# A change to a kernel

A Trainium2 kernel in raw Bass. Each change is traced through the code before it is run; then its result is given, and at the end why.

## The inputs

The reference program's inputs, by name, type and shape:

~~~text
x: float32 [2, 64, 1024]
ctx_4096: float32 [2, 1024, 1024]
L0_xattn_x1_scale: float32 [1]
L0_xattn_x1_zp: float32 [1]
L0_xattn_x2_scale: float32 [1]
L0_xattn_x2_zp: float32 [1]
L0_attn_wq: float32 [1024, 1024]
L0_attn_bq: float32 [1024]
L0_attn_wk: float32 [1024, 256]
L0_attn_bk: float32 [256]
L0_attn_wv: float32 [1024, 256]
L0_attn_bv: float32 [256]
L0_ffn_A: float32 [64, 16, 1024]
L0_ffn_B: float32 [64, 1024, 16]
L0_ffn_Wr: float32 [64, 1024]
L1_xattn_affine_w: float32 [16]
L1_xattn_affine_b: float32 [1]
L1_attn_Wq: float32 [1024, 1024]
L1_attn_Wk: float32 [1024, 256]
L1_attn_Wv: float32 [1024, 256]
L1_attn_Wo: float32 [1024, 1024]
L1_ffn_route_w: float32 [8, 1024]
L1_ffn_A: float32 [8, 16, 1024]
L1_ffn_Bw: float32 [8, 1024, 16]
~~~

## The kernel

This version passes the check below. Parts that the changes do not touch are left out, as marked.

~~~python
from contextlib import ExitStack
import numpy as np
import concourse.bass as bass
from concourse import mybir
F32 = mybir.dt.float32
BF16 = mybir.dt.bfloat16
U32 = mybir.dt.uint32
ALU = mybir.AluOpType
ACT = mybir.ActivationFunctionType
AX = mybir.AxisListType
P = 128
NB = 2
S = 64
D = 1024
KT = D // P
HALF = 512
H, KV, DH = 32, 8, 32
DKV = KV * DH
NPTS = 1024
NN = 16
TILES = NB * NPTS // P
PTP = 64
KROWS = 24
LO, HI = 128, 8
EXPERTS, RANK = 64, 16
EXP1 = 8
SCALING0 = 2.0
QMAX = 255.0
QMID = 128.0
MAGIC = 12582912.0
EPS = 1e-5
ATTN_SCALE = float(1.0 / np.sqrt(np.float32(DH)))
LOWEST = -3.0e38
ONEHOT_AT = {1: 2, 2: 3, 3: 4, 4: 5, 5: 6, 6: 7}
MASKED = -1.0e30
NORM_OF = (0, 1, 2, 4, 5)
C_ID, C_COS, C_SIN, C_MASK, C_IOTA, C_PCOL, C_SELJ, C_SELK = 0, 128, 160, 192, 256, 264, 265, 273
C_ALL = 289
def shape_constants():
# ... lines 40 to 45 left out
    c[:, C_COS:C_COS + DH] = np.tile(np.cos(ang), (1, 2))
# ... lines 47 to 56 left out
def build(nc, A, out):
    with ExitStack() as ctx:
        sems = {}
        def sem(name):
            if name not in sems:
                sems[name] = ctx.enter_context(nc.semaphore(name))
            return sems[name]
        def sb(name, shape, dt=F32):
            return ctx.enter_context(nc.sbuf_tensor(name, shape, dt))
        ring = sb("ring", [P, 4 * 2048])
        arc = sb("arc", [P, 8192])
        ard = sb("ard", [P, 8192])
        are = sb("are", [P, 12288])
# ... lines 70 to 91 left out
        lof = sb("lof", [P, P])
        loT = sb("loT", [P, P], BF16)
        rt = sb("rt", [P, 6 * EXPERTS])
        tbl = bufZ[:, 0:192].rearrange("p (t c) -> p t c", t=3)
        tpart = sb("tpart", [P, 3, 64], BF16)
        wsel = sb("wsel", [P, 24])
        veps = sb("veps", [P, 1])
        bperm = sb("bperm", [P, 2, HALF])
        onesr = bufY[0:1, 1536:1536 + P]
        xout = bufX[:, 0:D]
        ident = cst[:, C_ID:C_ID + P]
        cosb = cst[:, C_COS:C_COS + DH]
        sinb = cst[:, C_SIN:C_SIN + DH]
# ... lines 105 to 109 left out
        dist_ps = ctx.enter_context(nc.psum_tensor("dist_ps", [P, NPTS], F32))
        bank = [dist_ps[:, 0:HALF], dist_ps[:, HALF:NPTS]] + [
            ctx.enter_context(nc.psum_tensor(f"bank{i}", [P, HALF], F32))[:, :] for i in range(2, 8)]
        c2 = arc[:, :].bitcast(BF16).rearrange("p (b k n) -> p b k n", b=NB, k=KT)
        BT = arc[:, :].rearrange("p (c n) -> p c n", c=KT)
        Wo = arc[:, :].rearrange("p (k n) -> p k n", k=KT)
        AT = ard[:, :].rearrange("p (k n) -> p k n", k=KT)
        Wq1 = ard[:, :].rearrange("p (k n) -> p k n", k=KT)
        W0 = are[:, :].rearrange("p (k n) -> p k n", k=KT)
        Wkv1 = are[:, 8192:12288].rearrange("p (k n) -> p k n", k=KT)
        LOb = [are[:, 0:8192].bitcast(BF16), ring[:, :].bitcast(BF16)]
        a1raw = are[:, 8192:9216]
        b1raw = are[:, 9216:10240].rearrange("p (k i r) -> p k i r", k=EXP1, i=8)
        rwraw = are[0:EXP1, 10240:11264]
        wrraw = ard[0:EXPERTS, 0:1024]
        slot = [ring[:, 2048 * i:2048 * i + 2048] for i in range(4)]
# ... lines 126 to 129 left out
        kTt = bufZ[:, 1024:1280].rearrange("p (a m) -> p a m", a=2)
        PT = bufX[:, :].rearrange("p (r c m) -> p r c m", r=4, c=4)
        BT1 = knn_d[:, :]
        gcopy = [bufZ[:, 256 + HALF * i:256 + HALF * (i + 1)] for i in range(2)]
        masked = [bufX[:, HALF * i:HALF * (i + 1)] for i in range(4)]
        knn_L = knn_rows[0:KROWS, 0:NPTS].bitcast(BF16).rearrange("r (b n) -> r b n", b=NB)
        knn_R = knn_rows[0:KROWS, NPTS:2 * NPTS].bitcast(BF16).rearrange("r (b n) -> r b n", b=NB)
# ... lines 137 to 143 left out
        def layer_weights(l):
            if l == 0:
                return (lambda k, h: W0[:, k, h * HALF:(h + 1) * HALF], lambda k: W0[:, k, D:D + DKV],
                        lambda k: W0[:, k, D + DKV:D + 2 * DKV])
            return (lambda k, h: Wq1[:, k, h * HALF:(h + 1) * HALF], lambda k: Wkv1[:, k, 0:DKV],
                    lambda k: Wkv1[:, k, DKV:2 * DKV])
        ctx_v = A["ctx_4096"].rearrange("b (k p) n -> b p k n", p=P)
        out_v = out.rearrange("b s d -> (b s) d")
        xy_scratch = nc.dram_tensor("xy_scratch", (5, 2 * NB, NPTS), BF16, kind="Internal").ap()
        sq_scratch = nc.dram_tensor("sq_scratch", (3, NB, NPTS), BF16, kind="Internal").ap()
        lo_scratch = nc.dram_tensor("lo_scratch", (NB, P, P), BF16, kind="Internal").ap()
        block = ctx.enter_context(nc.Block())
        @block.sync
        def _(sp):
            def load(dst, src, name):
                sp.dma_start(dst, src).then_inc(sem(name), 16)
            for b in range(NB):
                load(pts[:, 0:2, b * NPTS // PTP:(b + 1) * NPTS // PTP],
                     A["ctx_4096"][b, 0:2, :].rearrange("c (p i) -> p c i", p=PTP), "ld_xy")
            def load_ctx(i):
                if i >= 4:
                    sp.wait_ge(sem("c2_ready"), i - 3)
                b, kp = i // 4, i % 4
                load(slot[i % 4].rearrange("p (k n) -> p k n", k=2), ctx_v[b, :, 2 * kp:2 * kp + 2, :], f"ld_ctx{i}")
            load_ctx(0)
            sp.wait_ge(sem("parts_ready"), 3)
            sp.dma_start(xy_scratch.rearrange("t r (p i) -> p (t r) i", p=PTP),
                         xyp.rearrange("p t c (b i) -> p (t c b) i", b=NB)).then_inc(sem("parts_out"), 16)
            sp.dma_start(sq_scratch.rearrange("t r (p i) -> p (t r) i", p=PTP),
                         sqp.rearrange("p t (b i) -> p (t b) i", b=NB)).then_inc(sem("parts_out"), 16)
            load_ctx(1)
            sp.wait_ge(sem("knn_rows_set"), 2)
            sp.wait_ge(sem("parts_out"), 32)
            xy = xy_scratch.rearrange("t (c b) n -> (t c) b n", c=2)
            for r in range(3):
# ... lines 179 to 187 left out
            for i in range(4):
                sp.wait_ge(sem("c2_ready"), 5 + i)
                load(slot[i].rearrange("p (c n) -> p c n", c=2),
                     A["L0_ffn_A"].rearrange("(c k) r d -> (k r) c d", c=KT)[:, 2 * i:2 * i + 2, :], f"ld_a{i}")
            for i in range(4):
                sp.wait_ge(sem("prep_filled"), 4 * i + 4)
                load(slot[i].rearrange("p (k n) -> p k n", k=16),
                     A["L0_ffn_B"].rearrange("k (p i) r -> p k (i r)", i=8)[:, 16 * i:16 * i + 16, :], f"ld_b{i}")
            sp.wait_ge(sem("qkv_done"), 1)
            load(a1raw, A["L1_ffn_A"].rearrange("e r d -> (e r) d"), "ld_f1")
            load(b1raw.rearrange("p k i r -> p k (i r)"), A["L1_ffn_Bw"].rearrange("k (p i) r -> p k (i r)", i=8), "ld_f1")
            load(rwraw, A["L1_ffn_route_w"], "ld_f1")
            sp.wait_ge(sem("h0_filled"), 2)
            load(Wq1, A["L1_attn_Wq"].rearrange("(k p) n -> p k n", p=P), "ld_wq")
            sp.wait_ge(sem("ffn0_filled"), 2)
            load(Wo, A["L1_attn_Wo"].rearrange("(k p) n -> p k n", p=P), "ld_wo")
            sp.wait_ge(sem("f1_filled"), 5)
            load(Wkv1[:, :, 0:DKV], A["L1_attn_Wk"].rearrange("(k p) n -> p k n", p=P), "ld_wk")
            load(Wkv1[:, :, DKV:2 * DKV], A["L1_attn_Wv"].rearrange("(k p) n -> p k n", p=P), "ld_wv")
            sp.wait_ge(sem("out_ready"), 2)
            sp.dma_start(out_v, xout).then_inc(sem("stored"), 16)
            sp.wait_ge(sem("stored"), 16)
        @block.tensor
        def _(pe):
            mm, tp = nc.tensor.matmul, nc.tensor.transpose
            def dist(t):
                b, u, n4 = t // 8, (t // 4) % 2, t % 4
                if t == 0:
                    pe.wait_ge(sem("ld_knn"), 8 * 16)
                if t:
                    pe.wait_ge(sem("dist_free"), t)
                q = knn_L[:, b, :].rearrange("r (u i n) -> r u n i", u=2, n=4)[:, u, n4, :]
                for h in range(2):
                    m = mm(bank[h][:, :], q, knn_R[:, b, h * HALF:(h + 1) * HALF], start=True, stop=True)
                m.then_inc(sem("dist_ready"), 1)
            def transpose_x(n):
                for h in range(2):
                    pe.wait_ge(sem("xn_ready"), 2 * NORM_OF[n] + h + 1)
                    for k in range(4 * h, 4 * h + 4):
                        m = tp(bank[2 + h][:, (k % 4) * P:(k % 4 + 1) * P], xn[:, k * P:(k + 1) * P], ident)
                    m.then_inc(sem("xnT_filled"), 1)
            def prep(g, bk):
                s, j = (g // 4) % 4, g % 4
                if g >= 16:
                    pe.wait_ge(sem("perm_ready"), g - 15)
                elif j == 0:
                    pe.wait_ge(sem(f"ld_a{s}"), 16)
                for q in range(4):
                    if g < 16:
                        k, c = 2 * j + q // 2, q % 2
                        src = slot[s][:, c * D + k * P:c * D + (k + 1) * P]
                    else:
                        src = bperm[:, g % 2, q * P:(q + 1) * P]
                    m = tp(bank[bk][:, q * P:(q + 1) * P], src, ident)
                m.then_inc(sem("prep_filled"), 1)
            def preps(first, n, banks):
                for i in range(n):
                    if i >= len(banks):
                        pe.wait_ge(sem("prep_evac"), first + i - len(banks) + 1)
                    prep(first + i, banks[i % len(banks)])
            def qkv(l, at):
# ... lines 249 to 262 left out
            def transpose_low(b):
                pe.wait_ge(sem("lo_ready"), b + 1)
                tp(bank[7][:, P:2 * P], lof[:, :], ident).then_inc(sem("loT_filled"), 1)
            def attention(l, at, prep_a, prep_b):
                qkv(l, at)
                if prep_a:
                    pe.wait_ge(sem("ld_wr"), 16)
                    for k in range(KT):
                        m = tp(bank[4][:, k * EXPERTS:(k + 1) * EXPERTS], wrraw[:, k * P:(k + 1) * P],
                               ident[0:EXPERTS, 0:EXPERTS])
                    m.then_inc(sem("wrT_filled"), 1)
                    dist(7)
                    preps(*prep_a)
                    pe.wait_ge(sem("prep_evac"), prep_a[0] + prep_a[1])
                pe.wait_ge(sem("rope_done"), 3 * (l + 1))
                for h in range(2):
                    for c in range(4):
                        m = tp(bank[2 + h][:, c * P:(c + 1) * P], bufX[:, (4 * h + c) * P:(4 * h + c + 1) * P], ident)
                    m.then_inc(sem("qT_filled"), 1)
                for a in range(2):
                    m = tp(bank[6][:, a * P:(a + 1) * P], bufX[:, D + a * P:D + (a + 1) * P], ident)
                m.then_inc(sem("kT_filled"), 1)
                pe.wait_ge(sem("qkT_ready"), 3 * (l + 1))
                def scores(r):
                    for a in range(2):
                        for j in range(4):
                            for b in range(NB):
                                m = mm(bank[2 + r][S * b:S * b + S, (4 * a + j) * S:(4 * a + j + 1) * S],
                                       qT[32 * r:32 * r + 32, 4 * a + j, S * b:S * b + S],
                                       kTt[32 * r:32 * r + 32, a, S * b:S * b + S], start=True, stop=True)
                    m.then_inc(sem("scores_filled"), 1)
                def probs_transposed(r):
                    pe.wait_ge(sem("probs_ready"), 4 * l + r + 1)
                    for c in range(4):
                        m = tp(bank[2 + r][:, c * P:(c + 1) * P], bufY[:, r * HALF + c * P:r * HALF + (c + 1) * P], ident)
                    m.then_inc(sem("PT_filled"), 1)
                for r in range(3):
                    scores(r)
                if l == 0:
                    scores(3)
                    dist(8)
                    pe.wait_ge(sem("v_ready"), 4)
                    preps(*prep_b)
                    dist(9)
                    probs_transposed(0)
                    pe.wait_ge(sem("prep_evac"), prep_b[0] + prep_b[1])
                else:
                    probs_transposed(0)
                    scores(3)
                pe.wait_ge(sem("v_ready"), 4 * (l + 1))
                for r in range(4):
                    if r < 3:
                        probs_transposed(r + 1)
                    pe.wait_ge(sem("PT_ready"), 4 * l + r + 1)
                    for c in range(4):
                        g = 4 * (c // 2) + r
                        o = (2 * g + c % 2) * DH
                        for dup in range(2):
                            for b in range(NB):
                                m = mm(bank[6 + dup][S * b:S * b + S, o:o + DH],
                                       PT[S * dup:S * dup + S, r, c, S * b:S * b + S],
                                       vsb[S * dup:S * dup + S, b, g * DH:(g + 1) * DH], start=True, stop=True)
                m.then_inc(sem("attn_filled"), 1)
# ... lines 326 to 354 left out
            for h in range(2):
                for k in range(KT):
                    if k == 2:
                        dist(11 + h)
                    m = mm(bank[4 + h][:, :], xnTk[:, k, :], AT[:, k, h * HALF:(h + 1) * HALF],
                           start=(k == 0), stop=(k == KT - 1))
                m.then_inc(sem("h0_filled"), 1)
            preps(24, 8, (2, 3))
            dist(13)
            pe.wait_ge(sem("prep_evac"), 32)
            pe.wait_ge(sem("hg_ready"), 2)
            for h in range(2):
# ... lines 367 to 369 left out
            pe.wait_ge(sem("hgT_ready"), 2)
            for h in range(2):
                for c in range(KT):
                    if c == 2:
                        dist(14 + h)
                    m = mm(bank[6 + h][:, :], xnTk[:, c, :], BT[:, c, h * HALF:(h + 1) * HALF],
                           start=(c == 0), stop=(c == KT - 1))
                m.then_inc(sem("ffn0_filled"), 1)
            pe.wait_ge(sem("ld_f1"), 48)
            for h in range(2):
                for k in range(4):
                    m = tp(bank[2 + h][:, k * P:(k + 1) * P], a1raw[:, (4 * h + k) * P:(4 * h + k + 1) * P], ident)
                m.then_inc(sem("f1_filled"), 1)
            for h in range(2):
                pe.wait_ge(sem("perm_ready"), 17 + h)
                for i in range(4):
                    m = tp(bank[4 + h][:, i * P:(i + 1) * P], bperm[:, h, i * P:(i + 1) * P], ident)
                m.then_inc(sem("f1_filled"), 1)
            pe.wait_ge(sem("xn_ready"), 8)
            pe.wait_ge(sem("wsel_ready"), 1)
# ... lines 390 to 392 left out
            for k in range(KT):
                m = tp(bank[7][:, k * EXP1:(k + 1) * EXP1], rwraw[:, k * P:(k + 1) * P], ident[0:EXP1, 0:EXP1])
            m.then_inc(sem("f1_filled"), 1)
            pe.wait_ge(sem("f1_evac"), 5)
            transpose_low(1)
            pe.wait_ge(sem("table_ready"), 1)
            for g in range(TILES):
                b = g // 8
                if g % 2 == 0:
                    pe.wait_ge(sem("onehot_ready"), g // 2 + 1)
                if g >= 4:
                    pe.wait_ge(sem("gather_copied") if g % 2 else sem("gather_masked"), g // 2 - 1)
                for kk in range(NN):
                    blk = (g % 8) * NN + kk
# ... lines 407 to 411 left out
            R = bufY[:, 0:D].rearrange("p (u j m) -> p u j m", u=2, j=4)
# ... lines 413 to 421 left out
            for h in range(2):
                for c in range(4):
                    m = tp(bank[2 + h][:, c * P:(c + 1) * P], xn[:, (4 * h + c) * P:(4 * h + c + 1) * P], ident)
                m.then_inc(sem("oT_filled"), 1)
            pe.wait_ge(sem("ld_wo"), 16)
            pe.wait_ge(sem("oT_ready"), 2)
            for h in range(2):
# ... lines 429 to 437 left out
            pe.wait_ge(sem("wh_ready"), 1)
            tp(bank[7][:, 0:P], xn[:, 0:P], ident).then_inc(sem("whT_filled"), 1)
            pe.wait_ge(sem("whT_ready"), 1)
            for h in range(2):
# ... lines 442 to 444 left out
        def _(act):
            cp = nc.scalar.copy
            def scale_ctx(i):
                act.wait_ge(sem(f"ld_ctx{i}"), 16)
                nc.scalar.activation(slot[i % 4], slot[i % 4], ACT.Relu, bias=z2, scale=r2)\
                    .then_inc(sem("ctx_scaled"), 1)
            def permute(g):
                if g < 16:
                    s, j = g // 4, g % 4
                    if j == 0:
                        act.wait_ge(sem(f"ld_b{s}"), 16)
                    src = slot[s].rearrange("p (c k i r) -> p c i k r", c=2, k=8, i=8)[:, j // 2, 4 * (j % 2):4 * (j % 2) + 4]
                else:
                    src = b1raw.rearrange("p k i r -> p i k r")[:, 4 * (g - 16):4 * (g - 16) + 4]
                if g >= 2:
                    act.wait_ge(sem("prep_filled"), 16 + g - 1)
                cp(bperm[:, g % 2, :].rearrange("p (i k r) -> p i k r", i=4, k=8), src).then_inc(sem("perm_ready"), 1)
            def evac_preps(first, n, banks):
                if first >= 16:
                    permute(first - 16)
                    permute(first - 15)
                for i in range(n):
                    g, bk = first + i, banks[i % len(banks)]
                    act.wait_ge(sem("prep_filled"), g + 1)
                    s, j = (g // 4) % 4, g % 4
                    if g < 16:
                        dst = AT[:, 2 * j:2 * j + 2, 256 * s:256 * s + 256]
                        src = bank[bk][:, :].rearrange("p (k n) -> p k n", k=2)
                    else:
                        dst = BT[:, 2 * s + j // 2, (j % 2) * HALF:(j % 2 + 1) * HALF]
                        src = bank[bk][:, :]
                    cp(dst, src).then_inc(sem("prep_evac"), 1)
                    if g >= 16 and i + 2 < n:
                        permute(g - 14)
            def attention(l, prep_a, prep_b):
                if prep_a:
                    act.wait_ge(sem("wrT_filled"), 1)
                    cp(wrT[:, :, :].rearrange("p k e -> p (k e)"), bank[4][:, :]).then_inc(sem("wrT_ready"), 1)
                    evac_preps(*prep_a)
                act.wait_ge(sem("qkv_done"), l + 1)
                for b in range(NB):
                    for dup in range(2):
                        cp(vsb[S * dup:S * dup + S, b, :], bank[7][S * b:S * b + S, 0:DKV]).then_inc(sem("v_ready"), 1)
                for h in range(2):
                    act.wait_ge(sem("qT_filled"), 2 * l + h + 1)
                    cp(bufZ[:, h * HALF:(h + 1) * HALF], bank[2 + h][:, :]).then_inc(sem("qkT_ready"), 1)
                act.wait_ge(sem("kT_filled"), l + 1)
                cp(bufZ[:, D:D + 2 * P], bank[6][:, 0:2 * P]).then_inc(sem("qkT_ready"), 1)
                def exponentials(r):
                    act.wait_ge(sem("scores_shifted"), 4 * l + r + 1)
                    p = bufY[:, r * HALF:(r + 1) * HALF]
                    nc.scalar.activation(p, p, ACT.Exp, scale=ATTN_SCALE).then_inc(sem("probs_ready"), 1)
                def evac_probs(r):
                    act.wait_ge(sem("PT_filled"), 4 * l + r + 1)
                    cp(bufX[:, r * HALF:(r + 1) * HALF], bank[2 + r][:, :]).then_inc(sem("PT_ready"), 1)
                exponentials(0)
                exponentials(1)
                if l == 0:
                    exponentials(2)
                    exponentials(3)
                    evac_preps(*prep_b)
                    for r in range(4):
                        evac_probs(r)
                else:
                    for r in range(2):
                        evac_probs(r)
                        exponentials(2 + r)
                    evac_probs(2)
                    evac_probs(3)
            def load(dst, src, name):
                act.dma_start(dst, src).then_inc(sem(name), 16)
            load(x[:, :], A["x"].rearrange("b s d -> (b s) d"), "ld_x")
            for i, n in enumerate(("L0_xattn_x1_scale", "L0_xattn_x1_zp", "L0_xattn_x2_scale", "L0_xattn_x2_zp")):
# ... lines 518 to 527 left out
            for h in range(2):
                act.wait_ge(sem("xnT_filled"), h + 1)
                for b in range(NB):
                    src = bank[2 + h][:, :].rearrange("p (k m) -> p k m", k=4)[:, :, S * b:S * b + S]
                    cp(c1T[:, 4 * h:4 * h + 4, b, S * b:S * b + S], src).then_inc(sem("xnT_ready"), 1)
            for i in range(2, 8):
                scale_ctx(i)
# ... lines 535 to 541 left out
            def evac_stage(n):
                for h in range(2):
                    act.wait_ge(sem("xnT_filled"), 2 * n + h + 1)
                    cp(xnT[:, h * HALF:(h + 1) * HALF], bank[2 + h][:, :]).then_inc(sem("xnT_ready"), 1)
            evac_stage(1)
            attention(0, (0, 8, (2, 3)), (8, 8, (6, 7)))
            evac_preps(16, 8, (2, 3, 4, 5))
            evac_stage(2)
            act.wait_ge(sem("loT_filled"), 1)
            cp(loT[:, :], bank[7][:, P:2 * P]).then_inc(sem("loT_ready"), 1)
            act.wait_ge(sem("route_top"), 1)
            nc.scalar.activation(rt[:, 256:320], rt[:, 0:64], ACT.Exp, bias=rstd[:, 2:3]).then_inc(sem("route_exp"), 1)
            evac_preps(24, 8, (2, 3))
            for h in range(2):
                act.wait_ge(sem("hgT_filled"), h + 1)
                cp(xnT[:, h * HALF:(h + 1) * HALF], bank[2 + h][:, :]).then_inc(sem("hgT_ready"), 1)
            act.wait_ge(sem("ld_f1"), 48)
            permute(16)
            permute(17)
            act.wait_ge(sem("dist_ready"), TILES)
            for h in range(2):
                act.wait_ge(sem("f1_filled"), h + 1)
                cp(w1T[:, 4 * h:4 * h + 4, EXP1:EXP1 + P], bank[2 + h][:, :].rearrange("p (k n) -> p k n", k=4))\
                    .then_inc(sem("f1_evac"), 1)
            act.wait_ge(sem("tile_done"), TILES)
            for h in range(2):
                act.wait_ge(sem("f1_filled"), h + 3)
                cp(BT1[:, h * HALF:(h + 1) * HALF], bank[4 + h][:, :]).then_inc(sem("f1_evac"), 1)
            act.wait_ge(sem("f1_filled"), 5)
            cp(w1T[:, :, 0:EXP1], bank[7][:, 0:KT * EXP1].rearrange("p (k n) -> p k n", k=KT)).then_inc(sem("f1_evac"), 1)
            act.wait_ge(sem("loT_filled"), 2)
            act.wait_ge(sem("flat_done"), 16)
            cp(loT[:, :], bank[7][:, P:2 * P]).then_inc(sem("loT_ready"), 1)
            for p in range(TILES // 2):
                act.wait_ge(sem("gather_filled"), 2 * p + 2)
                if p >= 2:
                    act.wait_ge(sem("pool_masked"), p - 1)
                cp(gcopy[p % 2], bank[3 + 2 * (p % 2)][:, :]).then_inc(sem("gather_copied"), 1)
            evac_stage(3)
            attention(1, None, None)
            for h in range(2):
                act.wait_ge(sem("oT_filled"), h + 1)
                cp(xnT[:, h * HALF:(h + 1) * HALF], bank[2 + h][:, :]).then_inc(sem("oT_ready"), 1)
            evac_stage(4)
            act.wait_ge(sem("whT_filled"), 1)
            cp(xnTk[:, 0, :], bank[7][:, 0:P]).then_inc(sem("whT_ready"), 1)
        @block.vector
        def _(dve):
            v = nc.vector
            chain = [0]
            def link(ins):
                chain[0] += 1
                ins.then_inc(sem("dve_chain"), 1)
                dve.wait_ge(sem("dve_chain"), chain[0])
            def statistics(h, view=None):
                return v.bn_stats(stats[:, h, :], x[:, h * HALF:(h + 1) * HALF] if view is None else view)
            def normalise(n, meanwhile=None):
                v.bn_aggr(mv[:, :], stats[:, :, :]).then_inc(sem("stats_ready"), 1)
                if meanwhile:
                    meanwhile()
                dve.wait_ge(sem("rstd_ready"), n + 1)
                for h in range(2):
                    c = slice(h * HALF, (h + 1) * HALF)
                    ins = v.tensor_scalar(xn[:, c], x[:, c], mv[:, 0:1], rstd[:, 0:1], ALU.subtract, ALU.mult)
                    if n:
                        ins.then_inc(sem("xn_ready"), 1)
                return ins
            def nearest(t):
                dve.wait_ge(sem("dist_ready"), t + 1)
                link(v.max(v8[:, 0, :], dist_ps[:, :]))
                v.max_index(idx[:, t, 0:8], v8[:, 0, :], dist_ps[:, :])
                v.match_replace(knn_d[:, :], v8[:, 0, :], dist_ps[:, :], LOWEST).then_inc(sem("dist_free"), 1)
            def next_nearest(t):
                dve.wait_ge(sem("dist_free"), t + 1)
                link(v.max(v8[:, 1, :], knn_d[:, :]))
                v.max_index(idx[:, t, 8:16], v8[:, 1, :], knn_d[:, :]).then_inc(sem("tile_done"), 1)
            def neighbours(t):
                nearest(t)
                next_nearest(t)
            def low_parts(b):
                ib = idx[:, 8 * b:8 * b + 8, :].rearrange("p t k -> p (t k)")
                dve.wait_ge(sem("tile_done"), 8 * (b + 1))
                if b:
                    dve.wait_ge(sem("loT_ready"), 1)
                link(v.tensor_scalar(lohi[:, :], ib, LO - 1, None, ALU.bitwise_and))
                v.tensor_copy(lof[:, :], lohi[:, :]).then_inc(sem("lo_ready"), 1)
                dve.wait_ge(sem("lo_ready"), b + 1)
            def high_parts(b):
                ib = idx[:, 8 * b:8 * b + 8, :].rearrange("p t k -> p (t k)")
                link(v.tensor_scalar(lohi[:, :], ib, 7, None, ALU.logical_shift_right))
                link(v.tensor_tensor(hioh[:, P * b:P * b + P, :], lohi[:, :].unsqueeze(2).to_broadcast([P, P, HI]),
                                     iota8.unsqueeze(1).to_broadcast([P, P, HI]), ALU.is_equal))
            def onehot(q):
                b, c = q // 4, q % 4
                dve.wait_ge(sem("lo_bcast"), q + 1)
                a = LOb[b][:, 4096 * c:4096 * c + 4096]
                v.tensor_scalar(a, a, pcol, None, ALU.is_equal).then_inc(sem("onehot_ready"), 1)
            def round_ctx(i):
                dve.wait_ge(sem("ctx_scaled"), i + 1)
                v.tensor_scalar(slot[i % 4], slot[i % 4], QMAX, MAGIC, ALU.min, ALU.add).then_inc(sem("ctx_rounded"), 1)
            def rope(src, lo, g):
                hd, nr = DH // 2, src.shape[1] // (g * DH)
                ps = src.rearrange("p (r j d) -> p r j d", j=g, d=DH)
                flat, prod = bufX[:, lo:lo + nr * g * DH], bufZ[:, lo:lo + nr * g * DH]
                dst = flat.rearrange("p (j r d) -> p r j d", j=g, d=DH)
                a = prod.rearrange("p (j r d) -> p r j d", j=g, d=DH)
                def table(t, w):
                    return t.unsqueeze(1).unsqueeze(1).to_broadcast([P, nr, g, w])
                v.tensor_tensor(a, ps, table(cosb, DH), ALU.mult)
                v.tensor_tensor(dst[:, :, :, 0:hd], ps[:, :, :, hd:DH], table(sinb[:, 0:hd], hd), ALU.mult)
                link(v.tensor_tensor(dst[:, :, :, hd:DH], ps[:, :, :, 0:hd], table(sinb[:, hd:DH], hd), ALU.mult))
                v.tensor_tensor(flat, flat, prod, ALU.add).then_inc(sem("rope_done"), 1)
            def attention(l, mid, late):
                for h in range(2):
                    dve.wait_ge(sem("q_filled"), 2 * l + h + 1)
                    rope(bank[4 + h], h * HALF, 4)
                    for t in mid[h]:
                        neighbours(t)
                dve.wait_ge(sem("k_filled"), l + 1)
                rope(bank[6][:, 0:DKV], D, 1)
                for t in mid[2]:
                    neighbours(t)
                smv = smx[:, :].rearrange("p (a r j) -> p r a j", a=2, r=4)
                sdv = sden[:, :].rearrange("p (a r j) -> p r a j", a=2, r=4)
                for r in range(4):
                    dve.wait_ge(sem("scores_filled"), 4 * l + r + 1)
                    ps = bank[2 + r][:, :].rearrange("p (c m) -> p c m", c=8)
                    pd = bufY[:, r * HALF:(r + 1) * HALF].rearrange("p (c m) -> p c m", c=8)
                    mx = rt[:, 8 * r:8 * r + 8]
                    if l:
                        link(v.tensor_tensor(pd, ps, maskb.unsqueeze(1).to_broadcast([P, 8, S]), ALU.add))
                        ps = pd
                    link(v.tensor_reduce(mx, ps, AX.X, ALU.max))
                    v.tensor_tensor(pd, ps, mx.unsqueeze(2).to_broadcast([P, 8, S]), ALU.subtract)\
                        .then_inc(sem("scores_shifted"), 1)
                if late:
                    neighbours(late[0])
                    low_parts(0)
                    high_parts(0)
                for r in range(4):
                    dve.wait_ge(sem("probs_ready"), 4 * l + r + 1)
                    ins = v.tensor_reduce(sdv[:, r], bufY[:, r * HALF:(r + 1) * HALF].rearrange("p (a j m) -> p a j m", a=2, j=4),
                                          AX.X, ALU.add)
                link(ins)
                link(v.reciprocal(smx[:, :], sden[:, :]))
                for t in late[1:]:
                    neighbours(t)
                dve.wait_ge(sem("attn_filled"), l + 1)
                rd = smx[:, :].rearrange("p (g u) -> p g u", u=2)
                ov = xn[:, :].rearrange("p (g u d) -> p g u d", g=16, u=2)
                for u in range(2):
                    ins = v.tensor_tensor(ov[:, :, u, :], bank[6 + u][:, :].rearrange("p (g d) -> p g d", g=16),
                                          rd[:, :, u].unsqueeze(2).to_broadcast([P, 16, DH]), ALU.mult)
                return ins
            def add_to_x(first, last=False):
                ins = v.tensor_tensor(x[:, :], x[:, :], first, ALU.add)
                link(ins)
# ... lines 699 to 709 left out
            def quantiser():
                dve.wait_ge(sem("ld_scal"), 64)
                v.reciprocal(sc2[:, 0:1], s1).then_inc(sem("scal_ready"), 1)
                v.reciprocal(sc2[:, 1:2], s2).then_inc(sem("scal_ready"), 1)
                v.tensor_scalar(sc2[:, 2:3], z1, -1.0, QMID, ALU.mult, ALU.add).then_inc(sem("scal_ready"), 1)
                v.tensor_scalar(sc2[:, 3:4], z2, -1.0, QMID, ALU.mult, ALU.add).then_inc(sem("scal_ready"), 1)
                v.tensor_tensor(sc2[:, 4:5], s1, s2, ALU.mult).then_inc(sem("scal_ready"), 1)
                dve.wait_ge(sem("scal_ready"), 5)
# ... lines 718 to 779 left out
            for h in range(2):
# ... lines 781 to 783 left out
                v.tensor_tensor(xn[:, h * HALF:(h + 1) * HALF].rearrange("p (e r) -> p e r", r=RANK),
                                bank[4 + h][:, :].rearrange("p (e r) -> p e r", r=RANK),
                                G[:, 32 * h:32 * h + 32].unsqueeze(2).to_broadcast([P, 32, RANK]), ALU.mult)\
                    .then_inc(sem("hg_ready"), 1)
                neighbours(12 + h)
            neighbours(14)
            for h in range(2):
                dve.wait_ge(sem("ffn0_filled"), h + 1)
                xv = x[:, :].rearrange("p (q i) -> p i q", i=8)[:, 4 * h:4 * h + 4, :]
                ins = v.scalar_tensor_tensor(out=xv, in0=bank[6 + h][:, :].rearrange("p (i q) -> p i q", i=4),
                                             scalar=sc2[:, 11:12], in1=xv, op0=ALU.mult, op1=ALU.add)
                link(ins)
                ins = statistics(h, xv)
                if h == 0:
                    neighbours(15)
            link(ins)
            normalise(3)
            low_parts(1)
            dve.wait_ge(sem("table_filled"), 1)
            link(v.tensor_copy(tbl[:, 0, :].rearrange("p (m h) -> p m h", m=8),
                               bank[6][:, 0:64].rearrange("p (h m) -> p m h", m=8)))
            link(v.tensor_copy(tpart[:, 0, :], tbl[:, 0, :]))
            link(v.tensor_tensor(tbl[:, 1, :], tbl[:, 0, :], tpart[:, 0, :], ALU.subtract))
            link(v.tensor_copy(tpart[:, 1, :], tbl[:, 1, :]))
            link(v.tensor_tensor(tbl[:, 2, :], tbl[:, 1, :], tpart[:, 1, :], ALU.subtract))
            v.tensor_copy(tpart[:, 2, :], tbl[:, 2, :]).then_inc(sem("table_ready"), 1)
            onehot(0)
            onehot(1)
            high_parts(1)
            R = bufY[:, 0:D].rearrange("p (u j b m) -> p u b j m", u=2, j=4, b=NB)
            def fold(g):
                b, u, n4 = g // 8, (g // 4) % 2, g % 4
                v.tensor_reduce(R[:, u, b, :, n4 * NN:(n4 + 1) * NN].rearrange("p j k -> p k j"),
                                masked[2 * (g % 2) + g // 2 % 2].rearrange("p (k j h) -> p k j h", k=NN, j=4),
                                AX.X, ALU.add).then_inc(sem("gather_done"), 1)
# ... lines 819 to 858 left out
            v.tensor_tensor(xn[:, 0:P].rearrange("p (e r) -> p e r", r=RANK),
                            bank[6][:, EXP1:EXP1 + P].rearrange("p (e r) -> p e r", r=RANK),
                            rt[:, 16:24].unsqueeze(2).to_broadcast([P, EXP1, RANK]), ALU.mult).then_inc(sem("wh_ready"), 1)
            xo = xout.rearrange("p (q i) -> p i q", i=8)
            for h in range(2):
# ... lines 864 to 868 left out
        def _(pool):
# ... lines 870 to 875 left out
            def power(n):
                pool.wait_ge(sem("stats_ready"), n + 1)
                g.tensor_scalar(veps[:, :], mv[:, 1:2], EPS, None, ALU.add).then_inc(sem("veps_ready"), 1)
                pool.wait_ge(sem("veps_ready"), n + 1)
                g.tensor_tensor(rstd[:, 0:1], veps[:, :], rstd[:, 1:2], ALU.pow).then_inc(sem("rstd_ready"), 1)
            def low_row(b):
                pool.wait_ge(sem("loT_ready"), b + 1)
                pool.wait_ge(sem("qkv_done"), 1) if b == 0 else pool.wait_ge(sem("prep_filled"), 32)
                g.dma_start(lo_scratch[b], loT[:, :]).then_inc(sem("flat_done"), 16)
                pool.wait_ge(sem("flat_done"), 16 * (b + 1))
                g.dma_start(LOb[b][0:1, :], lo_scratch[b].rearrange("p n -> (p n)").unsqueeze(0)).then_inc(sem("row_done"), 16)
            def broadcast_low(q):
                b, c = q // 4, q % 4
                pool.wait_ge(sem("row_done"), 16 * (b + 1))
                a = LOb[b][:, 4096 * c:4096 * c + 4096]
                g.partition_broadcast(a, a[0:1, :], P).then_inc(sem("lo_bcast"), 1)
            power(0)
            for i in range(8):
                pool.wait_ge(sem("ctx_rounded"), i + 1)
                b, kp = i // 4, i % 4
                g.tensor_scalar(c2[:, b, 2 * kp:2 * kp + 2, :].rearrange("p k n -> p (k n)"), slot[i % 4], 1.0,
                                -(MAGIC + QMID), ALU.mult, ALU.add).then_inc(sem("c2_ready"), 1)
            power(1)
            power(2)
            low_row(0)
            for q in range(4):
                broadcast_low(q)
            power(3)
            low_row(1)
            for p in range(TILES // 2):
                gr = 2 * p + 1
                pool.wait_ge(sem("gather_copied"), p + 1)
                if p >= 2:
                    pool.wait_ge(sem("gather_done"), 2 * p - 2)
                g.tensor_tensor(masked[2 + p % 2].rearrange("p (k j h) -> p k j h", k=NN, j=4),
                                gcopy[p % 2].rearrange("p (k j h) -> p k j h", k=NN, j=4),
# ... lines 912 to 917 left out
_INS = ["x", "ctx_4096", "L0_xattn_x1_scale", "L0_xattn_x1_zp", "L0_xattn_x2_scale", "L0_xattn_x2_zp",
# ... lines 919 to 921 left out
def kernel(**inputs):
# ... lines 923 to 926 left out
    for name in _INS + ["consts"]:
        a = shape_constants() if name == "consts" else np.ascontiguousarray(inputs[name])
        arrays[f"in_{name}"] = a
        args[name] = nc.dram_tensor(f"in_{name}", a.shape, mybir.dt.from_np(a.dtype), kind="ExternalInput").ap()
    out = nc.dram_tensor("out", (NB, S, D), F32, kind="ExternalOutput").ap()
# ... lines 932 to 935 left out
~~~

## The check

Each version is built for the chip and then run in the instruction-level simulator with its race detector on. The run must end, and the outputs must be finite and agree with the reference within bounds. A version can fail by a data race, a semaphore race, a deadlock, NaN or inf, wrong values, a read of memory that it has not written, or a refusal by the build. The simulator fills memory that was never written with NaN and refuses most reads of bytes that still belong to an earlier tile.

## Change 1, to the kernel above

~~~diff
--- before.py
+++ after.py
@@ -96,7 +96,7 @@
         tpart = sb("tpart", [P, 3, 64], BF16)
         wsel = sb("wsel", [P, 24])
         veps = sb("veps", [P, 1])
-        bperm = sb("bperm", [P, 2, HALF])
+        bperm = sb("bperm", [P, 2 * HALF])
         onesr = bufY[0:1, 1536:1536 + P]
         xout = bufX[:, 0:D]
         ident = cst[:, C_ID:C_ID + P]
@@ -130,6 +130,7 @@
         kTt = bufZ[:, 1024:1280].rearrange("p (a m) -> p a m", a=2)
         PT = bufX[:, :].rearrange("p (r c m) -> p r c m", r=4, c=4)
         BT1 = knn_d[:, :]
+        permuted = [(are if u < 4 else ring)[:, 1024 * (u % 4):1024 * (u % 4) + 1024] for u in range(8)] + [bperm[:, :]]
         gcopy = [bufZ[:, 256 + HALF * i:256 + HALF * (i + 1)] for i in range(2)]
         masked = [bufX[:, HALF * i:HALF * (i + 1)] for i in range(4)]
         knn_L = knn_rows[0:KROWS, 0:NPTS].bitcast(BF16).rearrange("r (b n) -> r b n", b=NB)
@@ -197,13 +198,22 @@
             load(a1raw, A["L1_ffn_A"].rearrange("e r d -> (e r) d"), "ld_f1")
             load(b1raw.rearrange("p k i r -> p k (i r)"), A["L1_ffn_Bw"].rearrange("k (p i) r -> p k (i r)", i=8), "ld_f1")
             load(rwraw, A["L1_ffn_route_w"], "ld_f1")
+            def low_row(b):
+                sp.wait_ge(sem("loT_ready"), b + 1)
+                sp.dma_start(lo_scratch[b], loT[:, :]).then_inc(sem("flat_done"), 16)
+                sp.wait_ge(sem("flat_done"), 16 * (b + 1))
+                sp.wait_ge(sem("prep_filled"), 24 + 8 * b)
+                load(LOb[b][0:1, :], lo_scratch[b].rearrange("p n -> (p n)").unsqueeze(0), "row_done")
+            low_row(0)
             sp.wait_ge(sem("h0_filled"), 2)
             load(Wq1, A["L1_attn_Wq"].rearrange("(k p) n -> p k n", p=P), "ld_wq")
+            low_row(1)
+            sp.wait_ge(sem("f1_filled"), 3)
+            sp.wait_ge(sem("perm_ready"), 9)
+            load(Wkv1[:, :, 0:DKV], A["L1_attn_Wk"].rearrange("(k p) n -> p k n", p=P), "ld_wk")
+            load(Wkv1[:, :, DKV:2 * DKV], A["L1_attn_Wv"].rearrange("(k p) n -> p k n", p=P), "ld_wv")
             sp.wait_ge(sem("ffn0_filled"), 2)
             load(Wo, A["L1_attn_Wo"].rearrange("(k p) n -> p k n", p=P), "ld_wo")
-            sp.wait_ge(sem("f1_filled"), 5)
-            load(Wkv1[:, :, 0:DKV], A["L1_attn_Wk"].rearrange("(k p) n -> p k n", p=P), "ld_wk")
-            load(Wkv1[:, :, DKV:2 * DKV], A["L1_attn_Wv"].rearrange("(k p) n -> p k n", p=P), "ld_wv")
             sp.wait_ge(sem("out_ready"), 2)
             sp.dma_start(out_v, xout).then_inc(sem("stored"), 16)
             sp.wait_ge(sem("stored"), 16)
@@ -229,7 +239,7 @@
             def prep(g, bk):
                 s, j = (g // 4) % 4, g % 4
                 if g >= 16:
-                    pe.wait_ge(sem("perm_ready"), g - 15)
+                    pe.wait_ge(sem("perm_ready"), (g - 16) // 2 + 1)
                 elif j == 0:
                     pe.wait_ge(sem(f"ld_a{s}"), 16)
                 for q in range(4):
@@ -237,7 +247,8 @@
                         k, c = 2 * j + q // 2, q % 2
                         src = slot[s][:, c * D + k * P:c * D + (k + 1) * P]
                     else:
-                        src = bperm[:, g % 2, q * P:(q + 1) * P]
+                        o = (g % 2) * HALF + q * P
+                        src = permuted[(g - 16) // 2][:, o:o + P]
                     m = tp(bank[bk][:, q * P:(q + 1) * P], src, ident)
                 m.then_inc(sem("prep_filled"), 1)
             def preps(first, n, banks):
@@ -359,8 +370,9 @@
                     m = mm(bank[4 + h][:, :], xnTk[:, k, :], AT[:, k, h * HALF:(h + 1) * HALF],
                            start=(k == 0), stop=(k == KT - 1))
                 m.then_inc(sem("h0_filled"), 1)
+            dist(13)
             preps(24, 8, (2, 3))
-            dist(13)
+            dist(14)
             pe.wait_ge(sem("prep_evac"), 32)
             pe.wait_ge(sem("hg_ready"), 2)
             for h in range(2):
@@ -370,20 +382,22 @@
             pe.wait_ge(sem("hgT_ready"), 2)
             for h in range(2):
                 for c in range(KT):
-                    if c == 2:
-                        dist(14 + h)
+                    if h == 0 and c == 3:
+                        dist(15)
                     m = mm(bank[6 + h][:, :], xnTk[:, c, :], BT[:, c, h * HALF:(h + 1) * HALF],
                            start=(c == 0), stop=(c == KT - 1))
                 m.then_inc(sem("ffn0_filled"), 1)
+            pe.wait_ge(sem("lo_ready"), 2)
+            tp(bank[0][:, P:2 * P], lof[:, :], ident).then_inc(sem("loT_filled"), 1)
             pe.wait_ge(sem("ld_f1"), 48)
             for h in range(2):
                 for k in range(4):
                     m = tp(bank[2 + h][:, k * P:(k + 1) * P], a1raw[:, (4 * h + k) * P:(4 * h + k + 1) * P], ident)
                 m.then_inc(sem("f1_filled"), 1)
             for h in range(2):
-                pe.wait_ge(sem("perm_ready"), 17 + h)
+                pe.wait_ge(sem("perm_ready"), 9)
                 for i in range(4):
-                    m = tp(bank[4 + h][:, i * P:(i + 1) * P], bperm[:, h, i * P:(i + 1) * P], ident)
+                    m = tp(bank[4 + h][:, i * P:(i + 1) * P], permuted[8][:, (4 * h + i) * P:(4 * h + i + 1) * P], ident)
                 m.then_inc(sem("f1_filled"), 1)
             pe.wait_ge(sem("xn_ready"), 8)
             pe.wait_ge(sem("wsel_ready"), 1)
@@ -394,7 +408,6 @@
                 m = tp(bank[7][:, k * EXP1:(k + 1) * EXP1], rwraw[:, k * P:(k + 1) * P], ident[0:EXP1, 0:EXP1])
             m.then_inc(sem("f1_filled"), 1)
             pe.wait_ge(sem("f1_evac"), 5)
-            transpose_low(1)
             pe.wait_ge(sem("table_ready"), 1)
             for g in range(TILES):
                 b = g // 8
@@ -448,21 +461,15 @@
                 act.wait_ge(sem(f"ld_ctx{i}"), 16)
                 nc.scalar.activation(slot[i % 4], slot[i % 4], ACT.Relu, bias=z2, scale=r2)\
                     .then_inc(sem("ctx_scaled"), 1)
-            def permute(g):
-                if g < 16:
-                    s, j = g // 4, g % 4
-                    if j == 0:
-                        act.wait_ge(sem(f"ld_b{s}"), 16)
-                    src = slot[s].rearrange("p (c k i r) -> p c i k r", c=2, k=8, i=8)[:, j // 2, 4 * (j % 2):4 * (j % 2) + 4]
+            def permute(u):
+                if u < 8:
+                    if u % 2 == 0:
+                        act.wait_ge(sem(f"ld_b{u // 2}"), 16)
+                    src = slot[u // 2][:, 1024 * (u % 2):1024 * (u % 2) + 1024].rearrange("p (k i r) -> p i k r", k=8, i=8)
                 else:
-                    src = b1raw.rearrange("p k i r -> p i k r")[:, 4 * (g - 16):4 * (g - 16) + 4]
-                if g >= 2:
-                    act.wait_ge(sem("prep_filled"), 16 + g - 1)
-                cp(bperm[:, g % 2, :].rearrange("p (i k r) -> p i k r", i=4, k=8), src).then_inc(sem("perm_ready"), 1)
+                    src = b1raw.rearrange("p k i r -> p i k r")
+                cp(permuted[u].rearrange("p (i k r) -> p i k r", i=8, k=8), src).then_inc(sem("perm_ready"), 1)
             def evac_preps(first, n, banks):
-                if first >= 16:
-                    permute(first - 16)
-                    permute(first - 15)
                 for i in range(n):
                     g, bk = first + i, banks[i % len(banks)]
                     act.wait_ge(sem("prep_filled"), g + 1)
@@ -474,8 +481,6 @@
                         dst = BT[:, 2 * s + j // 2, (j % 2) * HALF:(j % 2 + 1) * HALF]
                         src = bank[bk][:, :]
                     cp(dst, src).then_inc(sem("prep_evac"), 1)
-                    if g >= 16 and i + 2 < n:
-                        permute(g - 14)
             def attention(l, prep_a, prep_b):
                 if prep_a:
                     act.wait_ge(sem("wrT_filled"), 1)
@@ -545,19 +550,25 @@
                     cp(xnT[:, h * HALF:(h + 1) * HALF], bank[2 + h][:, :]).then_inc(sem("xnT_ready"), 1)
             evac_stage(1)
             attention(0, (0, 8, (2, 3)), (8, 8, (6, 7)))
+            for u in range(4):
+                permute(u)
             evac_preps(16, 8, (2, 3, 4, 5))
             evac_stage(2)
             act.wait_ge(sem("loT_filled"), 1)
             cp(loT[:, :], bank[7][:, P:2 * P]).then_inc(sem("loT_ready"), 1)
             act.wait_ge(sem("route_top"), 1)
             nc.scalar.activation(rt[:, 256:320], rt[:, 0:64], ACT.Exp, bias=rstd[:, 2:3]).then_inc(sem("route_exp"), 1)
+            for u in range(4, 8):
+                permute(u)
             evac_preps(24, 8, (2, 3))
             for h in range(2):
                 act.wait_ge(sem("hgT_filled"), h + 1)
                 cp(xnT[:, h * HALF:(h + 1) * HALF], bank[2 + h][:, :]).then_inc(sem("hgT_ready"), 1)
             act.wait_ge(sem("ld_f1"), 48)
-            permute(16)
-            permute(17)
+            permute(8)
+            act.wait_ge(sem("loT_filled"), 2)
+            act.wait_ge(sem("flat_done"), 16)
+            cp(loT[:, :], bank[0][:, P:2 * P]).then_inc(sem("loT_ready"), 1)
             act.wait_ge(sem("dist_ready"), TILES)
             for h in range(2):
                 act.wait_ge(sem("f1_filled"), h + 1)
@@ -569,9 +580,6 @@
                 cp(BT1[:, h * HALF:(h + 1) * HALF], bank[4 + h][:, :]).then_inc(sem("f1_evac"), 1)
             act.wait_ge(sem("f1_filled"), 5)
             cp(w1T[:, :, 0:EXP1], bank[7][:, 0:KT * EXP1].rearrange("p (k n) -> p k n", k=KT)).then_inc(sem("f1_evac"), 1)
-            act.wait_ge(sem("loT_filled"), 2)
-            act.wait_ge(sem("flat_done"), 16)
-            cp(loT[:, :], bank[7][:, P:2 * P]).then_inc(sem("loT_ready"), 1)
             for p in range(TILES // 2):
                 act.wait_ge(sem("gather_filled"), 2 * p + 2)
                 if p >= 2:
@@ -787,6 +795,8 @@
                     .then_inc(sem("hg_ready"), 1)
                 neighbours(12 + h)
             neighbours(14)
+            neighbours(15)
+            low_parts(1)
             for h in range(2):
                 dve.wait_ge(sem("ffn0_filled"), h + 1)
                 xv = x[:, :].rearrange("p (q i) -> p i q", i=8)[:, 4 * h:4 * h + 4, :]
@@ -795,10 +805,10 @@
                 link(ins)
                 ins = statistics(h, xv)
                 if h == 0:
-                    neighbours(15)
+                    onehot(0)
+                    high_parts(1)
             link(ins)
             normalise(3)
-            low_parts(1)
             dve.wait_ge(sem("table_filled"), 1)
             link(v.tensor_copy(tbl[:, 0, :].rearrange("p (m h) -> p m h", m=8),
                                bank[6][:, 0:64].rearrange("p (h m) -> p m h", m=8)))
@@ -807,9 +817,7 @@
             link(v.tensor_copy(tpart[:, 1, :], tbl[:, 1, :]))
             link(v.tensor_tensor(tbl[:, 2, :], tbl[:, 1, :], tpart[:, 1, :], ALU.subtract))
             v.tensor_copy(tpart[:, 2, :], tbl[:, 2, :]).then_inc(sem("table_ready"), 1)
-            onehot(0)
             onehot(1)
-            high_parts(1)
             R = bufY[:, 0:D].rearrange("p (u j b m) -> p u b j m", u=2, j=4, b=NB)
             def fold(g):
                 b, u, n4 = g // 8, (g // 4) % 2, g % 4
@@ -878,12 +886,6 @@
                 g.tensor_scalar(veps[:, :], mv[:, 1:2], EPS, None, ALU.add).then_inc(sem("veps_ready"), 1)
                 pool.wait_ge(sem("veps_ready"), n + 1)
                 g.tensor_tensor(rstd[:, 0:1], veps[:, :], rstd[:, 1:2], ALU.pow).then_inc(sem("rstd_ready"), 1)
-            def low_row(b):
-                pool.wait_ge(sem("loT_ready"), b + 1)
-                pool.wait_ge(sem("qkv_done"), 1) if b == 0 else pool.wait_ge(sem("prep_filled"), 32)
-                g.dma_start(lo_scratch[b], loT[:, :]).then_inc(sem("flat_done"), 16)
-                pool.wait_ge(sem("flat_done"), 16 * (b + 1))
-                g.dma_start(LOb[b][0:1, :], lo_scratch[b].rearrange("p n -> (p n)").unsqueeze(0)).then_inc(sem("row_done"), 16)
             def broadcast_low(q):
                 b, c = q // 4, q % 4
                 pool.wait_ge(sem("row_done"), 16 * (b + 1))
@@ -897,11 +899,9 @@
                                 -(MAGIC + QMID), ALU.mult, ALU.add).then_inc(sem("c2_ready"), 1)
             power(1)
             power(2)
-            low_row(0)
             for q in range(4):
                 broadcast_low(q)
             power(3)
-            low_row(1)
             for p in range(TILES // 2):
                 gr = 2 * p + 1
                 pool.wait_ge(sem("gather_copied"), p + 1)
~~~

### Trace

1. The hunks, in diff order:
- `bperm` becomes `[P, 2 * HALF]`, with the same bytes.
- `permuted` is new: u 0..3 lie in `are` 0:4096, u 4..7 in `ring` 0:4096, and u 8 in `bperm`.
- SP gains `low_row(0)` and `low_row(1)`. The `Wkv1` loads move ahead of `Wo`, and their wait changes from `f1_filled` 5 to `f1_filled` 3 plus `perm_ready` 9.
- PE `prep` uses new `perm_ready` counts and sources. `dist(13)`, `dist(14)` and `dist(15)` move. The second low transpose goes to `bank[0][:, P:2 * P]`, and `transpose_low(1)` goes away.
- ACT `permute` works in 1024-column units. The second `loT` copy moves earlier.
- DVE moves `neighbours(15)`, `low_parts(1)`, `onehot(0)` and `high_parts(1)`.
- Pool loses `low_row`.

2. Do the permuted units hold the same data? A slot holds 16 experts × 128 columns. For u=0 the source is `slot[0][:, 0:1024]`, viewed as k=8, i=8, r=16. For u=5 it is `slot[2][:, 1024:2048]`, and for u=7 `slot[3][:, 1024:2048]`. The old g=11 had s=2, j=3, c=1 and i 4..7. The new prep 27 takes u=5 with offset 512, which is again i 4..7. The values match. `prep` 16 waits for 1, 23 for 4 and 31 for 8, and nine permutes exist in all.

3. Does `permute(0..3)` overwrite live `are` data? W0 lies there, and ACT attention(0) has already executed `act.wait_ge(sem("qkv_done"), l + 1)`. The body of qkv is partly left out; the name and the SP use of the same semaphore place W0's reads before it. The row load into `LOb[0][0:1, :]` waits for `prep_filled` 24, after preps 16..23 have read u 0..3. That closes it.

4. Does `permute(4..7)` overwrite unread sources? u=4 writes `ring` 0:1024, read by u=0. u=7 writes 3072:4096, the second half of slot 1, read by u=3. The sources of u 4..7 are slots 2 and 3, which are disjoint from those targets. ACT waited for `prep_filled` 17..24 in between, and those preps follow `perm_ready` 1..4. The `LOb[1]` row load waits for `prep_filled` 32.

5. Do the moved distance tiles cycle? `dist(13)` waits for `dist_free` 13, from `nearest(12)`, which DVE issues after its first `hg_ready` work and which needs `h0_filled`. `dist(14)` needs `nearest(13)`, and `dist(15)` needs `nearest(14)`. DVE runs 12, 13, 14, 15 before it waits for `ffn0_filled`. ACT's `route_exp` precedes its preps. No cycle appears in the printed lines (367 to 369 and 781 to 783 are left out).

6. Is `bank[0]` free for the low transpose? PE waits for `lo_ready` 2. `low_parts(1)` waits for `tile_done` 16, so the reads of `dist_ps` by `nearest(15)` are finished. `lof` is rewritten only after `loT_ready` 1, so the first transpose has read it. ACT copies `bank[0]` after `loT_filled` 2 and overwrites `loT` after `flat_done` 16. The DMA has read it by then.

7. Is `row_done` still sound? Pool used to issue the second row load after its own waits for 16. SP now issues both, and between them it waits for `h0_filled`, `loT_ready`, `flat_done` and `prep_filled`, never for `row_done`. The chain to `loT_ready` 2 runs through DVE `low_parts(1)`, which precedes `onehot(0)` and its `lo_bcast` wait, so no printed line carries the first load's `row_done` count to SP. The Trainium skill's DMA page says that two DMAs in flight on one semaphore can fill one another's count. The wait for 16 could in principle be met by a mixture. In the usual timing the first row lands long before the second starts, so this is a weakness that depends on the schedule or on how strictly it is judged.

8. Which reads protect the moved `Wkv1` load? `Wkv1` is `are[:, 8192:12288]`, with 512 columns per k. `a1raw` lies at 8192:9216, `b1raw` at 9216:10240 and `rwraw` at `are[0:EXP1, 10240:11264]`. PE increments `f1_filled` twice for `a1raw` (1, 2) and twice for the `permuted[8]` transposes (3, 4). `perm_ready` 9 covers `b1raw`.

9. Which count covers `rwraw`? Its transposes are `tp(bank[7][:, k * EXP1:(k + 1) * EXP1], rwraw[:, k * P:(k + 1) * P], ...)`, followed by the next `f1_filled` increment. ACT copies that area after `act.wait_ge(sem("f1_filled"), 5)`, so this increment is the fifth. The old SP wait of 5 included it and the new wait of 3 does not.

10. Do the bytes overlap? `load(Wkv1[:, :, 0:DKV], ...)` writes 8192 + 512k to 8192 + 512k + 256. k=4 gives 10240:10496 and k=5 gives 10752:11008. The Wv load fills 10496:10752 and 11008:11264. Together they cover all 1024 columns of `rwraw` on partitions 0 to 7.

11. Might another line order the read first? SP passes `low_row(1)` at `loT_ready` 2, then `f1_filled` 3 and `perm_ready` 9. PE, after `f1_filled` 4, still waits for `xn_ready` 8 and `wsel_ready` 1 before reading `rwraw`. `xn_ready` 8 needs `normalise(3)`, after both `ffn0_filled` halves, `onehot(0)` and `high_parts(1)`. None of these waits of SP follows from the `rwraw` read, and PE has no wait for the `Wkv1` load before it. Lines 390 to 392 are left out, but they stand before the `rwraw` loop and cannot make SP wait for it. The DMA write and the PE reads are unordered, and the write would probably land first, giving wrong router weights as well.

12. Are the remaining moves safe? The `Wq1` load keeps `h0_filled` 2, and `Wo` keeps `ffn0_filled` 2. `high_parts(1)` rewrites `lohi` after `lo_ready` 2. Those close.

13. Weighing: the `Wkv1` load over `rwraw` is unordered on every schedule and touches the same SBUF bytes, so a data race is the leading forecast. The shared `row_done` count ranks second, as a semaphore race that could be reported earlier. Wrong values would be only a consequence of the first fault.

Verdict before the run: it fails with a data race (chance of passing: 4 in 100).

### Result

The version failed with a semaphore race.

~~~text
SemaphoreRace: SP (I-114) increments semaphore 131:row_done from 16 to 32 and is not ordered after Pool (I-2603)'s wait for it >= 16, which can be met by SP (I-107) (incremented it to 16) and also by this update: on hardware the wait may pass after either.
~~~

## Trying a fix

Step 7: SP I-107 makes row_done 16, I-114 makes it 32, and Pool I-2603 waits for 16. SP must wait for the first row before sending the second. Steps 9 to 11 name another fault; the Wkv1 wait must count the rwraw transposes, f1_filled 5.

~~~diff
--- before.py
+++ after.py
@@ -208,6 +208,7 @@
             sp.wait_ge(sem("h0_filled"), 2)
             load(Wq1, A["L1_attn_Wq"].rearrange("(k p) n -> p k n", p=P), "ld_wq")
+            sp.wait_ge(sem("row_done"), 16)
             low_row(1)
-            sp.wait_ge(sem("f1_filled"), 3)
+            sp.wait_ge(sem("f1_filled"), 5)
             sp.wait_ge(sem("perm_ready"), 9)
             load(Wkv1[:, :, 0:DKV], A["L1_attn_Wk"].rearrange("(k p) n -> p k n", p=P), "ld_wk")
~~~

SP's wait for row_done 16 orders the increment to 32 after the one Pool counts. Count 5 puts both Wkv1 loads after the rwraw reads. Neither wait closes a printed cycle: the first row needs nothing later from SP, and f1_filled 5 needs neither Wo nor Wkv1. Wo now queues behind that wait. The remaining risk is a fault in left-out lines or one that the early stop hid. Chance of passing: 85 in 100.

The patched version passed the check.

The pass confirms that SP's wait orders the two `row_done` increments, which cures the reported race; the patched version was not run on a chip. Count 5 was not tested alone, so no run proves the `rwraw` fault or its mend. It gives up part of the early issue: both `Wkv1` loads, and `Wo` behind them, wait for the `rwraw` transposes; in the kernel before the change, `Wo` did not. That `f1_filled` 5 needs neither load rested partly on left-out lines before the run; since SP issues all three loads after that wait and the run ended, the pass bears it out.

## Why change 1 failed

An increment that a `>=` wait did not count, and by which that wait could also be met, must be ordered after that wait, or after the increments it counted. The message shows that the first order is missing; SP's new wait supplies the second. Before the change, Pool's own program order put its four broadcast waits between the loads. A chip would read a stale row only if the first load were still in flight at the second; whether it would be is unclear.

The trace in hindsight. Step 7 found the mechanism and then discounted it: "a weakness that depends on the schedule or on how strictly it is judged". It let usual timing count. The check names a semaphore race as a failure, and the step had already shown that no printed wait orders SP's second increment.

Step 13 then put the `Wkv1` load first, although step 13 allowed that the semaphore race "could be reported earlier". SP's own order points that way between these two: `low_row(1)` stands before `load(Wkv1[:, :, 0:DKV], ...)`.

The second fault, in steps 8 to 11, recounts correctly: only the fifth `f1_filled` increment follows the `rwraw` transposes. No run reports it, and the patched version waits for that count. Its `perm_ready` 9 wait is then redundant, since PE waits for 9 before increments 3 and 4.

To carry over. When DMA issue moves off the engine that also waits for the DMA's semaphore, list the waits that engine's program order used to place between successive increments. If nothing, directly or through other engines, orders the later increment after the wait that does not count it or after the increments which that wait counts, treat the shared semaphore as a race, however far apart the loads seem in time.
